# A change to a kernel

A Trainium2 kernel in Tile for eight cores. Each change is traced through the code before it is run; then its result is given, and at the end why.

## The inputs

From the reference program:

~~~python
kernel_name = 'mk_seq_postln_d1_jaxref_r4_1cc643'
_drawn_inputs = setup_float32
def setup_float32(seed: int=0):
    np.random.seed(seed)
    _w = jnp.asarray
    def _L0_attn_setup():
        import jax, jax.numpy as jnp
        import numpy as np
        B, T, C = (4, 512, 256)
        H = 16
        D = C // H
        key = jax.random.key(0)
        k1, k2, k3, k4, k5 = jax.random.split(key, 5)
        s = 0.02
        return {'x': jax.random.normal(k1, (B, T, C), dtype=jnp.float32), 'Wqkv': jax.random.normal(k2, (C, 3 * C), dtype=jnp.float32) * s, 'bqkv': jnp.zeros((3 * C,), dtype=jnp.float32), 'Wout': jax.random.normal(k3, (C, C), dtype=jnp.float32) * s, 'bout': jnp.zeros((C,), dtype=jnp.float32)}
    _L0_attn_in = _L0_attn_setup()
    def _L0_ffn_setup():
        import jax, jax.numpy as jnp
        import numpy as np
        D_IN, D_HID = (256, 1024)
        def _ternary(key, shape):
            return jax.random.randint(key, shape, -1, 2).astype(jnp.float32)
        def _tlin(x, w, s):
            return jnp.einsum('bsi,oi->bso', x, w) * s
        key = jax.random.key(0)
        ks = jax.random.split(key, 12)
        inv = lambda fan: 1.0 / np.sqrt(fan).astype(np.float32)
        return {'x': jax.random.normal(ks[0], (4, 512, D_IN), dtype=jnp.float32), 'w1_w': _ternary(ks[1], (D_HID, D_IN)), 'w1_s': jax.random.uniform(ks[2], (D_HID,), dtype=jnp.float32) * inv(D_IN), 'w2_w': _ternary(ks[3], (D_HID, D_IN)), 'w2_s': jax.random.uniform(ks[4], (D_HID,), dtype=jnp.float32) * inv(D_IN), 'h1_w': _ternary(ks[5], (D_HID, D_HID)), 'h1_s': jax.random.uniform(ks[6], (D_HID,), dtype=jnp.float32) * inv(D_HID), 'h2_w': _ternary(ks[7], (D_HID, D_HID)), 'h2_s': jax.random.uniform(ks[8], (D_HID,), dtype=jnp.float32) * inv(D_HID), 'w3_w': _ternary(ks[9], (D_IN, D_HID)), 'w3_s': jax.random.uniform(ks[10], (D_IN,), dtype=jnp.float32) * inv(D_HID)}
    _L0_ffn_in = _L0_ffn_setup()
    _d = {'L0_attn_x': _L0_attn_in['x'], 'L0_attn_Wqkv': _L0_attn_in['Wqkv'], 'L0_attn_bqkv': _L0_attn_in['bqkv'], 'L0_attn_Wout': _L0_attn_in['Wout'], 'L0_attn_bout': _L0_attn_in['bout'], 'L0_ffn_w1_w': _L0_ffn_in['w1_w'], 'L0_ffn_w1_s': _L0_ffn_in['w1_s'], 'L0_ffn_w2_w': _L0_ffn_in['w2_w'], 'L0_ffn_w2_s': _L0_ffn_in['w2_s'], 'L0_ffn_h1_w': _L0_ffn_in['h1_w'], 'L0_ffn_h1_s': _L0_ffn_in['h1_s'], 'L0_ffn_h2_w': _L0_ffn_in['h2_w'], 'L0_ffn_h2_s': _L0_ffn_in['h2_s'], 'L0_ffn_w3_w': _L0_ffn_in['w3_w'], 'L0_ffn_w3_s': _L0_ffn_in['w3_s']}
    _x0 = _d['L0_attn_x']
    _d['L0_attn_x'] = jax.random.normal(jax.random.fold_in(jax.random.key(0), 1), (16, 512, 256), dtype=_x0.dtype)
    del _x0
    return _d
def setup_float32(seed=0):
    import zlib
    import numpy as np
    out = dict(_drawn_inputs(seed))
    spreads = {'L0_attn_bqkv': (0.0, 0.1), 'L0_attn_bout': (0.0, 0.1)}
    factors = {'L0_attn_Wqkv': 4.786,
     'L0_ffn_w1_w': 8.0,
     'L0_ffn_w1_s': 8.0,
     'L0_ffn_w2_w': 8.0,
     'L0_ffn_w2_s': 8.0,
     'L0_ffn_h1_w': 8.0,
     'L0_ffn_h1_s': 8.0,
     'L0_ffn_h2_w': 8.0,
     'L0_ffn_h2_s': 8.0,
     'L0_ffn_w3_w': 8.0,
     'L0_ffn_w3_s': 8.0}
    for name, (base, spread) in spreads.items():
        noise = np.random.default_rng([zlib.crc32(name.encode()), seed]).standard_normal(out[name].shape)
        drawn = base * np.exp(spread * noise) if base else spread * noise
        out[name] = jnp.asarray(drawn.astype(out[name].dtype))
    for name, factor in factors.items():
        out[name] = (out[name] * factor).astype(out[name].dtype)
    return out
def setup_inputs():
    return {k: jnp.asarray(v).astype(jnp.bfloat16) for k, v in setup_float32(0).items()}
~~~

## The kernel

This version passes the check below.

~~~python
import concourse.tile as tile
from concourse import bass, masks, mybir
BF = mybir.dt.bfloat16
F32 = mybir.dt.float32
I32 = mybir.dt.int32
ACT = mybir.ActivationFunctionType
ALU = mybir.AluOpType
AX = mybir.AxisListType
GROUPS = [list(range(8))]
SAFE = (4.0 * 60.0) ** 2
def input_shard_spec():
    return {"L0_attn_x": (("core_a", "core_b", "hbm"), None, None)}
def run(*gens):
    gens = [g for g in gens if g is not None]
    while gens:
        for g in list(gens):
            try:
                next(g)
            except StopIteration:
                gens.remove(g)
def kernel(tc, ins, outs):
    nc = tc.nc
    out = outs[0]
    with (
        tc.sbuf_pool(name="const", bufs=1) as cp,
        tc.sbuf_pool(name="work", bufs=2) as wp,
        tc.psum_pool(name="ps_s", bufs=1) as ps_s,
        tc.psum_pool(name="ps_v", bufs=1) as ps_v,
        tc.psum_pool(name="ps_m", bufs=3) as ps_m,
    ):
        Kernel(nc, tc, ins, out, cp, wp, ps_s, ps_v, ps_m).build()
class Kernel:
    def __init__(self, nc, tc, ins, out, cp, wp, ps_s, ps_v, ps_m):
        self.nc, self.tc, self.ins, self.out = nc, tc, ins, out
        self.cp, self.wp, self.ps_s, self.ps_v, self.ps_m = cp, wp, ps_s, ps_v, ps_m
    def mm_bank(self, dtype=F32, cols=512):
        return self.ps_m.tile([128, cols], dtype, name="mm", tag="mm")
    def setup(self):
        nc, cp, ins = self.nc, self.cp, self.ins
        x = ins["L0_attn_x"].flatten_outer_dims() if hasattr(ins["L0_attn_x"], "flatten_outer_dims") else ins["L0_attn_x"][:, :, :].flatten_outer_dims()
        self.xT = cp.tile([128, 2, 1024], BF, name="xT")
        nc.sync.dma_start_transpose(self.xT[:], x)
        wqkv = cp.tile([128, 2, 768], BF, name="wqkv")
        nc.scalar.dma_start(out=wqkv[:], in_=ins["L0_attn_Wqkv"][:, :].rearrange("(k p) n -> p k n", p=128))
        rows = cp.tile([1, 32 * 32], BF, name="rows")
        nc.vector.memset(rows[:], 0.0)
        rv = rows[:].rearrange("o (h d) -> o h d", d=32)
        nc.vector.memset(rv[:, 16:32, 16:17], 1.0)
        b = ins["L0_attn_bqkv"]
        nc.scalar.dma_start(out=rv[:, :, 0:16], in_=b[0:512].rearrange("(o h d) -> o h d", o=1, d=16))
        bv = cp.tile([128, 256], BF, name="bv")
        nc.gpsimd.dma_start(out=bv[:], in_=b[512:768].partition_broadcast(128))
        self.bv = bv
        self.x_sb = cp.tile([128, 2, 4, 256], BF, name="x_sb")
        nc.scalar.dma_start(out=self.x_sb[:], in_=x.rearrange("(b t p) c -> p b t c", p=128, b=2))
        self.w1T = cp.tile([128, 2, 1024], BF, name="w1T")
        self.w2T = cp.tile([128, 2, 1024], BF, name="w2T")
        self.h1T = cp.tile([128, 8, 1024], BF, name="h1T")
        self.h2T = cp.tile([128, 8, 1024], BF, name="h2T")
        w3T = cp.tile([128, 8, 256], BF, name="w3T")
        for t, n in ((self.w1T, "w1_w"), (self.w2T, "w2_w"), (self.h1T, "h1_w"), (self.h2T, "h2_w"), (w3T, "w3_w")):
            nc.sync.dma_start_transpose(t[:], ins["L0_ffn_" + n][:, :])
        self.wout = cp.tile([128, 2, 256], BF, name="wout")
        nc.gpsimd.dma_start(out=self.wout[:], in_=ins["L0_attn_Wout"][:, :].rearrange("(k p) n -> p k n", p=128))
        bo = cp.tile([128, 256], BF, name="bo")
        nc.gpsimd.dma_start(out=bo[:], in_=ins["L0_attn_bout"][:].partition_broadcast(128))
        srow = cp.tile([32, 128], BF, name="srow")
        for i, n in enumerate(("w1_s", "w2_s", "h1_s", "h2_s")):
            nc.gpsimd.dma_start(out=srow[8 * i : 8 * i + 8, :], in_=ins["L0_ffn_" + n][:].rearrange("(m p) -> m p", p=128))
        s3 = cp.tile([128, 256], BF, name="s3")
        nc.gpsimd.dma_start(out=s3[:], in_=ins["L0_ffn_w3_s"][:].partition_broadcast(128))
        self.wqk = cp.tile([128, 2, 32, 32], BF, name="wqk")
        nc.vector.memset(self.wqk[:, 0, :, 16:32], 0.0)
        nc.vector.memset(self.wqk[:, 1, :, 16:32], 0.0)
        wv = wqkv[:].rearrange("p k (h d) -> p k h d", d=16)
        for k in range(2):
            nc.vector.tensor_copy(self.wqk[:, k, :, 0:16], wv[:, k, 0:32, :])
        self.wv = wqkv
        self.ident = cp.tile([128, 128], BF, name="ident")
        masks.make_identity(nc, self.ident[:])
        one = cp.tile([1, 1], BF, name="one")
        nc.vector.memset(one[:], 1.0)
        pb = self.mm_bank()
        for m in range(8):
            nc.tensor.matmul(pb[:, m : m + 1], lhsT=rows[:, m * 128 : m * 128 + 128], rhs=one[:], start=True, stop=True)
        self.bqk = cp.tile([128, 8], F32, name="bqk")
        nc.vector.tensor_copy(self.bqk[:], pb[:, 0:8])
        pt = self.mm_bank(BF, 1024)
        nc.tensor.transpose(pt[:, 0:32], srow[:], self.ident[0:32, 0:32])
        self.sc = cp.tile([128, 4, 8], F32, name="sc")
        nc.vector.tensor_copy(self.sc[:], pt[:, 0:32].rearrange("p (a m) -> p a m", a=4))
        self.half1 = cp.tile([128, 8], F32, name="half1")
        nc.vector.tensor_scalar(self.half1[:], self.sc[:, 0, :], 0.5, None, op0=ALU.mult)
        self.s12 = cp.tile([128, 8], F32, name="s12")
        nc.vector.tensor_tensor(self.s12[:], self.half1[:], self.sc[:, 1, :], op=ALU.mult)
        self.eps = cp.tile([128, 2], F32, name="eps")
        nc.gpsimd.memset(self.eps[:], -0.5)
        self.xb = cp.tile([128, 2, 4, 256], F32, name="xb")
        for bb in range(2):
            for t in range(4):
                nc.gpsimd.tensor_tensor(self.xb[:, bb, t, :], self.x_sb[:, bb, t, :], bo[:], op=ALU.add)
        self.w3s = cp.tile([128, 8, 256], BF, name="w3s")
        for k in range(8):
            nc.gpsimd.tensor_tensor(self.w3s[:, k, :], w3T[:, k, :], s3[:], op=ALU.mult)
        self.blk = cp.tile([128, 32], BF, name="blk")
        nc.gpsimd.memset(self.blk[:], 0.0)
        for j in range(4):
            nc.gpsimd.memset(self.blk[32 * j : 32 * j + 32, j : j + 1], 1.0)
        self.mx = cp.tile([128, 2, 4], F32, name="mx")
        self.qT = [cp.tile([128, 4, 2, 128], BF, name=f"qT{c}") for c in range(4)]
        self.kT = [cp.tile([128, 4, 2, 128], BF, name=f"kT{c}") for c in range(4)]
        self.vA = [[cp.tile([128, 16, 17], BF, name=f"vA{b}{c}") for c in range(4)] for b in range(2)]
        for b_ in range(2):
            for c in range(4):
                nc.gpsimd.memset(self.vA[b_][c][:, :, 16:17], 1.0)
        self.x1 = [cp.tile([128, 2, 256], BF, name=f"x1_{c}") for c in range(4)]
        self.x1T = [cp.tile([128, 2, 256], BF, name=f"x1T_{c}") for c in range(4)]
        self.every = [cp.tile([128, 8, 2, 256], BF, name=f"every{c}") for c in range(4)]
        self.oc = [cp.tile([128, 2, 256], BF, name=f"oc{c}") for c in range(4)]
    def qkv(self, c):
        nc = self.nc
        xv = self.xT[:].rearrange("p k (b t q) -> p k b t q", b=2, t=4)
        wq = self.wqk[:].rearrange("p k h d -> p k (h d)")
        for mp in range(4):
            ps = self.mm_bank()
            for i in range(2):
                m = 2 * mp + i
                for k in range(2):
                    nc.tensor.matmul(
                        ps[:, i * 256 : i * 256 + 256], lhsT=wq[:, k, m * 128 : m * 128 + 128], rhs=xv[:, k, :, c, :], start=k == 0, stop=k == 1
                    )
            for i in range(2):
                m = 2 * mp + i
                dst = (self.qT if m < 4 else self.kT)[c][:, m % 4, :, :]
                src = ps[:, i * 256 : i * 256 + 256].rearrange("p (b q) -> p b q", b=2)
                if i == 0:
                    nc.scalar.activation(dst, src, ACT.Identity, bias=self.bqk[:, m : m + 1])
                else:
                    nc.vector.tensor_scalar(dst, src, self.bqk[:, m : m + 1], None, op0=ALU.add)
        ps = self.mm_bank()
        for b in range(2):
            for k in range(2):
                nc.tensor.matmul(
                    ps[:, b * 256 : b * 256 + 256], lhsT=xv[:, k, b, c, :], rhs=self.wv[:, k, 512:768], start=k == 0, stop=k == 1
                )
        for b in range(2):
            nc.vector.tensor_tensor(
                self.vA[b][c][:, :, 0:16],
                ps[:, b * 256 : b * 256 + 256].rearrange("p (h d) -> p h d", d=16),
                self.bv[:].rearrange("p (h d) -> p h d", d=16),
                op=ALU.add,
            )
    def norms(self, c):
        nc = self.nc
        ps = self.mm_bank()
        for i, t in enumerate((self.qT, self.kT)):
            sq = self.wp.tile([128, 4, 256], BF, name="sq", tag="sq")
            flat = t[c][:].rearrange("p g b q -> p g (b q)")
            nc.vector.tensor_tensor(sq[:], flat, flat, op=ALU.mult)
            for g in range(4):
                nc.tensor.matmul(
                    ps[32 * g : 32 * g + 32, i * 256 : i * 256 + 256], lhsT=self.blk[:], rhs=sq[:, g, :], start=True, stop=True, tile_position=(0, 32 * g)
                )
        nc.vector.tensor_reduce(self.mx[:, :, c], ps[:].rearrange("p (i q) -> p i q", i=2), axis=AX.X, op=ALU.max)
    def check(self):
        nc, cp = self.nc, self.cp
        m2 = cp.tile([128, 2], F32, name="m2")
        nc.vector.tensor_reduce(m2[:], self.mx[:], axis=AX.X, op=ALU.max)
        pr = cp.tile([128, 1], F32, name="pr")
        nc.vector.tensor_tensor(pr[:], m2[:, 0:1], m2[:, 1:2], op=ALU.mult)
        ok = cp.tile([128, 1], BF, name="ok")
        nc.vector.tensor_scalar(ok[:], pr[:], SAFE, None, op0=ALU.is_le)
        ones = cp.tile([128, 1], BF, name="ones")
        nc.vector.memset(ones[:], 1.0)
        ps = self.mm_bank()
        nc.tensor.matmul(ps[0:1, 0:1], lhsT=ok[:], rhs=ones[:], start=True, stop=True)
        cnt = cp.tile([1, 1], I32, name="cnt")
        nc.vector.tensor_copy(cnt[:], ps[0:1, 0:1])
        return nc.values_load(cnt[0:1, 0:1], min_val=0, max_val=128)
    def true_max(self):
        nc, wp = self.nc, self.wp
        cm = wp.tile([128, 128], F32, name="cm", tag="cm", bufs=1)
        nc.gpsimd.memset(cm[:], 0.0)
        nc.gpsimd.affine_select(out=cm[:], in_=cm[:], pattern=[[-1, 128]], compare_op=ALU.is_ge, fill=-3.0e38, base=0, channel_multiplier=1)
        for t in range(4):
            for b in range(2):
                neg = wp.tile([128, 16], F32, name="neg", tag="neg")
                for h in range(16):
                    g, j = h // 4, h % 4
                    ps = self.mm_bank()
                    for kt in range(t + 1):
                        nc.tensor.matmul(
                            ps[:, kt * 128 : kt * 128 + 128],
                            lhsT=self.qT[t][32 * j : 32 * j + 32, g, b, :],
                            rhs=self.kT[kt][32 * j : 32 * j + 32, g, b, :],
                            start=True, stop=True, tile_position=(32 * j, 0),
                        )
                    s = wp.tile([128, 512], F32, name="s_row", tag="s_row", bufs=1)
                    if t:
                        nc.vector.tensor_copy(s[:, 0 : t * 128], ps[:, 0 : t * 128])
                    nc.vector.tensor_tensor(s[:, t * 128 : t * 128 + 128], ps[:, t * 128 : t * 128 + 128], cm[:], op=ALU.add)
                    nc.vector.tensor_reduce(neg[:, h : h + 1], s[:, 0 : t * 128 + 128], axis=AX.X, op=ALU.max, negate=True)
                wide = wp.tile([128, 4, 4, 32], BF, name="wide", tag="wide", bufs=1)
                nc.vector.memset(wide[:], 0.0)
                nc.vector.tensor_copy(wide[:, :, :, 16], neg[:].rearrange("p (g j) -> p g j", g=4))
                pt = self.mm_bank(BF, 1024)
                wf = wide[:].rearrange("p g j d -> p g (j d)")
                for g in range(4):
                    nc.tensor.transpose(pt[:, g * 128 : g * 128 + 128], wf[:, g, :], self.ident[:])
                nc.vector.tensor_tensor(
                    self.qT[t][:, :, b, :], self.qT[t][:, :, b, :], pt[:, 0:512].rearrange("p (g q) -> p g q", g=4), op=ALU.add
                )
    def attn(self, t):
        nc, wp = self.nc, self.wp
        yT = wp.tile([128, 2, 2, 128], BF, name="yT", tag="yT")
        for b in range(2):
            pT = []
            for kt in range(t + 1):
                p = wp.tile([128, 16, 128], BF, name="pT", tag="pT", bufs=8)
                pT.append(p)
                S = [self.ps_s.tile([128, 2, 512], F32, name=f"S{i}", tag=f"S{i}") for i in range(2)]
                for g in range(4):
                    for j in range(4):
                        nc.tensor.matmul(
                            S[j // 2][:, j % 2, g * 128 : g * 128 + 128],
                            lhsT=self.kT[kt][32 * j : 32 * j + 32, g, b, :],
                            rhs=self.qT[t][32 * j : 32 * j + 32, g, b, :],
                            start=True, stop=True, tile_position=(32 * j, 0),
                        )
                for i in range(2):
                    pv = p[:, 8 * i : 8 * i + 8, :]
                    nc.scalar.activation(pv.rearrange("p h q -> p (h q)"), S[i][:].rearrange("p j n -> p (j n)"), ACT.Exp, scale=0.25)
                    if kt == t:
                        nc.gpsimd.affine_select(out=pv, in_=pv, pattern=[[0, 8], [1, 128]], compare_op=ALU.is_ge, fill=0.0, base=0, channel_multiplier=-1)
                    yield
            acc = self.ps_v.tile([128, 16, 17], F32, name="acc", tag="acc")
            for j in range(4):
                for g in range(4):
                    h = 4 * g + j
                    for kt in range(t + 1):
                        nc.tensor.matmul(acc[:, h, :], lhsT=pT[kt][:, 4 * j + g, :], rhs=self.vA[b][kt][:, h, :], start=kt == 0, stop=kt == t)
            rec = wp.tile([128, 16], F32, name="rec", tag="rec")
            nc.vector.reciprocal(rec[:], acc[:, :, 16])
            y = wp.tile([128, 16, 16], BF, name="y", tag="y")
            nc.vector.tensor_tensor(y[:], acc[:, :, 0:16], rec[:].unsqueeze(2).to_broadcast([128, 16, 16]), op=ALU.mult)
            pt = self.mm_bank(BF, 1024)
            yf = y[:].rearrange("p h d -> p (h d)")
            for k in range(2):
                nc.tensor.transpose(pt[:, k * 128 : k * 128 + 128], yf[:, k * 128 : k * 128 + 128], self.ident[:])
            nc.vector.tensor_copy(yT[:, :, b, :], pt[:, 0:256].rearrange("p (k q) -> p k q", k=2))
            yield
        po = self.mm_bank()
        for b in range(2):
            for k in range(2):
                nc.tensor.matmul(po[:, b * 256 : b * 256 + 256], lhsT=yT[:, k, b, :], rhs=self.wout[:, k, :], start=k == 0, stop=k == 1)
        self.layernorm(po, self.xb[:, :, t, :], self.x1[t])
        pt = self.mm_bank(BF, 1024)
        for b in range(2):
            for k in range(2):
                nc.tensor.transpose(pt[:, k * 256 + b * 128 : k * 256 + b * 128 + 128], self.x1[t][:, b, k * 128 : k * 128 + 128], self.ident[:])
        nc.vector.tensor_copy(self.x1T[t][:].rearrange("p k n -> p (k n)"), pt[:, 0:512])
        yield
    def layernorm(self, ps, res, dst):
        nc, wp = self.nc, self.wp
        z = wp.tile([128, 2, 256], F32, name="z", tag="z")
        st = wp.tile([128, 2, 6], F32, name="st", tag="st")
        ag = wp.tile([128, 2, 2], F32, name="ag", tag="ag")
        ve = wp.tile([128, 2], F32, name="ve", tag="ve")
        rs = wp.tile([128, 2], F32, name="rs", tag="rs")
        nc.vector.tensor_tensor(z[:], ps[:].rearrange("p (b n) -> p b n", b=2), res, op=ALU.add)
        for b in range(2):
            nc.vector.bn_stats(st[:, b, :], z[:, b, :])
            nc.vector.bn_aggr(ag[:, b, :], st[:, b, :])
        nc.gpsimd.tensor_scalar(ve[:], ag[:, :, 1], 1e-5, None, op0=ALU.add)
        nc.gpsimd.tensor_tensor(rs[:], ve[:], self.eps[:], op=ALU.pow)
        for b in range(2):
            nc.vector.tensor_scalar(dst[:, b, :], z[:, b, :], ag[:, b, 0:1], rs[:, b : b + 1], op0=ALU.subtract, op1=ALU.mult)
    def ffn1(self, c):
        nc, wp = self.nc, self.wp
        self.h0 = wp.tile([128, 8, 256], BF, name="h0", tag="h0", bufs=1)
        for m in range(8):
            ps = self.mm_bank()
            for i, w in enumerate((self.w1T, self.w2T)):
                for k in range(2):
                    nc.tensor.matmul(ps[:, i * 256 : i * 256 + 256], lhsT=w[:, k, m * 128 : m * 128 + 128], rhs=self.x1T[c][:, k, :], start=k == 0, stop=k == 1)
            th = wp.tile([128, 256], F32, name="th", tag="th")
            nc.scalar.activation(th[:], ps[:, 0:256], ACT.Tanh, scale=self.half1[:, m : m + 1])
            a = wp.tile([128, 256], F32, name="a", tag="a")
            nc.vector.scalar_tensor_tensor(a[:], th[:], 1.0, ps[:, 0:256], op0=ALU.add, op1=ALU.mult)
            nc.vector.scalar_tensor_tensor(self.h0[:, m, :], ps[:, 256:512], self.s12[:, m : m + 1], a[:], op0=ALU.mult, op1=ALU.mult)
            yield
    def hidden(self, src, w, si):
        nc, wp = self.nc, self.wp
        dst = wp.tile([128, 8, 256], BF, name="hh", tag=f"hh{si}", bufs=1)
        for mp in range(4):
            ps = self.mm_bank()
            for i in range(2):
                m = 2 * mp + i
                for k in range(8):
                    nc.tensor.matmul(ps[:, i * 256 : i * 256 + 256], lhsT=w[:, k, m * 128 : m * 128 + 128], rhs=src[:, k, :], start=k == 0, stop=k == 7)
            for i in range(2):
                m = 2 * mp + i
                nc.scalar.activation(dst[:, m, :], ps[:, i * 256 : i * 256 + 256], ACT.Gelu, scale=self.sc[:, si, m : m + 1])
        return dst
    def gelus(self, c):
        self.hg = self.hidden(self.hidden(self.h0, self.h1T, 2), self.h2T, 3)
    def last(self, c):
        nc = self.nc
        hg = self.hg
        ps = self.mm_bank()
        for b in range(2):
            for k in range(8):
                nc.tensor.matmul(ps[:, b * 256 : b * 256 + 256], lhsT=hg[:, k, b * 128 : b * 128 + 128], rhs=self.w3s[:, k, :], start=k == 0, stop=k == 7)
        self.layernorm(ps, self.x1[c][:], self.oc[c])
        ev = self.every[c]
        cc = self.cc
        inc = cc.remote_dma_broadcast_einops(ev[:], self.oc[c][:], remote_sem=cc.sems[c], repeat="R p b f -> S p R b f")
        cc.wait_inc(cc.sems[c], inc, acquire=[ev[:]])
        nc.sync.dma_start(
            out=self.out.rearrange("r (t p) f -> t p r f", p=128)[c],
            in_=ev[:].rearrange("p r b f -> p (r b) f"),
        )
    def build(self):
        nc, tc = self.nc, self.tc
        self.setup()
        for c in range(4):
            self.qkv(c)
            self.norms(c)
        safe = self.check()
        with tc.If(safe < 128):
            self.true_max()
        with tc.manual_schedule(engines={mybir.EngineType.Activation}):
            run(self.attn(0))
            run(self.ffn1(0), self.attn(1))
            with tc.collective(replica_groups=GROUPS, shared_outs=[e[:] for e in self.every], sems=4) as cc:
                self.cc = cc
                for c in range(4):
                    self.gelus(c)
                    self.last(c)
                    if c < 3:
                        run(self.ffn1(c + 1), self.attn(c + 2) if c < 2 else None)
~~~

## The check

Each version is built for the chip and then run in the instruction-level simulator with its race detector on. The run must end, and the outputs must be finite and agree with the reference within bounds. A version can fail by a data race, a semaphore race, a deadlock, NaN or inf, wrong values, a read of memory that it has not written, or a refusal by the build. The simulator fills memory that was never written with NaN and refuses most reads of bytes that still belong to an earlier tile. Tile gives a tile its slot at its first write; tiles of one tag take their slots in the order in which the code first writes them, while other ready work may be reordered; a deadlock over slots is found when the kernel is built.

## Change 1, to the kernel above

~~~diff
--- before.py
+++ after.py
@@ -62,10 +62,13 @@
             nc.sync.dma_start_transpose(t[:], ins["L0_ffn_" + n][:, :])
         self.wout = cp.tile([128, 2, 256], BF, name="wout")
         nc.gpsimd.dma_start(out=self.wout[:], in_=ins["L0_attn_Wout"][:, :].rearrange("(k p) n -> p k n", p=128))
-        bo = cp.tile([128, 256], BF, name="bo")
-        nc.gpsimd.dma_start(out=bo[:], in_=ins["L0_attn_bout"][:].partition_broadcast(128))
-        srow = cp.tile([32, 128], BF, name="srow")
-        for i, n in enumerate(("w1_s", "w2_s", "h1_s", "h2_s")):
+        self.bo = cp.tile([1, 256], BF, name="bo")
+        nc.gpsimd.dma_start(out=self.bo[:], in_=ins["L0_attn_bout"][:].rearrange("(o n) -> o n", o=1))
+        s12 = cp.tile([128, 2, 1024], BF, name="s12")
+        nc.gpsimd.dma_start(out=s12[:, 0, :], in_=ins["L0_ffn_w1_s"][:].partition_broadcast(128))
+        nc.gpsimd.dma_start(out=s12[:, 1, :], in_=ins["L0_ffn_w2_s"][:].partition_broadcast(128))
+        srow = cp.tile([16, 128], BF, name="srow")
+        for i, n in enumerate(("h1_s", "h2_s")):
             nc.gpsimd.dma_start(out=srow[8 * i : 8 * i + 8, :], in_=ins["L0_ffn_" + n][:].rearrange("(m p) -> m p", p=128))
         s3 = cp.tile([128, 256], BF, name="s3")
         nc.gpsimd.dma_start(out=s3[:], in_=ins["L0_ffn_w3_s"][:].partition_broadcast(128))
@@ -86,27 +89,20 @@
         self.bqk = cp.tile([128, 8], F32, name="bqk")
         nc.vector.tensor_copy(self.bqk[:], pb[:, 0:8])
         pt = self.mm_bank(BF, 1024)
-        nc.tensor.transpose(pt[:, 0:32], srow[:], self.ident[0:32, 0:32])
-        self.sc = cp.tile([128, 4, 8], F32, name="sc")
-        nc.vector.tensor_copy(self.sc[:], pt[:, 0:32].rearrange("p (a m) -> p a m", a=4))
-        self.half1 = cp.tile([128, 8], F32, name="half1")
-        nc.vector.tensor_scalar(self.half1[:], self.sc[:, 0, :], 0.5, None, op0=ALU.mult)
-        self.s12 = cp.tile([128, 8], F32, name="s12")
-        nc.vector.tensor_tensor(self.s12[:], self.half1[:], self.sc[:, 1, :], op=ALU.mult)
+        nc.tensor.transpose(pt[:, 0:16], srow[:], self.ident[0:16, 0:16])
+        self.sc = cp.tile([128, 2, 8], F32, name="sc")
+        nc.vector.tensor_copy(self.sc[:], pt[:, 0:16].rearrange("p (a m) -> p a m", a=2))
         self.eps = cp.tile([128, 2], F32, name="eps")
         nc.gpsimd.memset(self.eps[:], -0.5)
-        self.xb = cp.tile([128, 2, 4, 256], F32, name="xb")
-        for bb in range(2):
-            for t in range(4):
-                nc.gpsimd.tensor_tensor(self.xb[:, bb, t, :], self.x_sb[:, bb, t, :], bo[:], op=ALU.add)
+        self.ones_row = cp.tile([1, 128], BF, name="ones_row")
+        nc.vector.memset(self.ones_row[:], 1.0)
+        self.s12, self.s3, self.w3T = s12, s3, w3T
         self.w3s = cp.tile([128, 8, 256], BF, name="w3s")
-        for k in range(8):
-            nc.gpsimd.tensor_tensor(self.w3s[:, k, :], w3T[:, k, :], s3[:], op=ALU.mult)
-        self.blk = cp.tile([128, 32], BF, name="blk")
+        self.blk = cp.tile([128, 4], BF, name="blk")
         nc.gpsimd.memset(self.blk[:], 0.0)
         for j in range(4):
             nc.gpsimd.memset(self.blk[32 * j : 32 * j + 32, j : j + 1], 1.0)
-        self.mx = cp.tile([128, 2, 4], F32, name="mx")
+        self.nrm = cp.tile([128, 4, 64], F32, name="nrm")
         self.qT = [cp.tile([128, 4, 2, 128], BF, name=f"qT{c}") for c in range(4)]
         self.kT = [cp.tile([128, 4, 2, 128], BF, name=f"kT{c}") for c in range(4)]
         self.vA = [[cp.tile([128, 16, 17], BF, name=f"vA{b}{c}") for c in range(4)] for b in range(2)]
@@ -117,6 +113,15 @@
         self.x1T = [cp.tile([128, 2, 256], BF, name=f"x1T_{c}") for c in range(4)]
         self.every = [cp.tile([128, 8, 2, 256], BF, name=f"every{c}") for c in range(4)]
         self.oc = [cp.tile([128, 2, 256], BF, name=f"oc{c}") for c in range(4)]
+    def scale_up(self):
+        nc = self.nc
+        for i, w in enumerate((self.w1T, self.w2T)):
+            for k in range(2):
+                nc.vector.tensor_tensor(w[:, k, :], w[:, k, :], self.s12[:, i, :], op=ALU.mult)
+    def scale_down(self):
+        nc = self.nc
+        for k in range(8):
+            nc.gpsimd.tensor_tensor(self.w3s[:, k, :], self.w3T[:, k, :], self.s3[:], op=ALU.mult)
     def qkv(self, c):
         nc = self.nc
         xv = self.xT[:].rearrange("p k (b t q) -> p k b t q", b=2, t=4)
@@ -129,14 +134,13 @@
                     nc.tensor.matmul(
                         ps[:, i * 256 : i * 256 + 256], lhsT=wq[:, k, m * 128 : m * 128 + 128], rhs=xv[:, k, :, c, :], start=k == 0, stop=k == 1
                     )
-            for i in range(2):
-                m = 2 * mp + i
-                dst = (self.qT if m < 4 else self.kT)[c][:, m % 4, :, :]
-                src = ps[:, i * 256 : i * 256 + 256].rearrange("p (b q) -> p b q", b=2)
-                if i == 0:
-                    nc.scalar.activation(dst, src, ACT.Identity, bias=self.bqk[:, m : m + 1])
-                else:
-                    nc.vector.tensor_scalar(dst, src, self.bqk[:, m : m + 1], None, op0=ALU.add)
+            dst = (self.qT if mp < 2 else self.kT)[c][:, 2 * (mp % 2) : 2 * (mp % 2) + 2, :, :].rearrange("p g b q -> p g (b q)")
+            src = ps[:].rearrange("p (g n) -> p g n", g=2)
+            if mp % 2 == 0 and c < 3:
+                for i in range(2):
+                    nc.scalar.activation(dst[:, i, :], src[:, i, :], ACT.Identity, bias=self.bqk[:, 2 * mp + i : 2 * mp + i + 1])
+            else:
+                nc.vector.tensor_tensor(dst, src, self.bqk[:, 2 * mp : 2 * mp + 2].unsqueeze(2).to_broadcast([128, 2, 256]), op=ALU.add)
         ps = self.mm_bank()
         for b in range(2):
             for k in range(2):
@@ -154,29 +158,35 @@
         nc = self.nc
         ps = self.mm_bank()
         for i, t in enumerate((self.qT, self.kT)):
-            sq = self.wp.tile([128, 4, 256], BF, name="sq", tag="sq")
-            flat = t[c][:].rearrange("p g b q -> p g (b q)")
-            nc.vector.tensor_tensor(sq[:], flat, flat, op=ALU.mult)
+            sq = self.wp.tile([128, 4, 2, 128], BF, name="sq", tag=f"sq{i}")
+            (nc.vector if i == 0 else nc.gpsimd).tensor_tensor(sq[:], t[c][:], t[c][:], op=ALU.mult)
             for g in range(4):
-                nc.tensor.matmul(
-                    ps[32 * g : 32 * g + 32, i * 256 : i * 256 + 256], lhsT=self.blk[:], rhs=sq[:, g, :], start=True, stop=True, tile_position=(0, 32 * g)
-                )
-        nc.vector.tensor_reduce(self.mx[:, :, c], ps[:].rearrange("p (i q) -> p i q", i=2), axis=AX.X, op=ALU.max)
+                for b in range(2):
+                    o = b * 32 + i * 16 + 4 * g
+                    nc.tensor.matmul(ps[:, o : o + 4], lhsT=sq[:, g, b, :], rhs=self.blk[:], start=True, stop=True)
+        nc.vector.tensor_copy(self.nrm[:, c, :], ps[:, 0:64])
     def check(self):
         nc, cp = self.nc, self.cp
-        m2 = cp.tile([128, 2], F32, name="m2")
-        nc.vector.tensor_reduce(m2[:], self.mx[:], axis=AX.X, op=ALU.max)
-        pr = cp.tile([128, 1], F32, name="pr")
+        m1 = cp.tile([128, 32], F32, name="m1")
+        nc.vector.tensor_reduce(m1[:], self.nrm[:].rearrange("p c (b n) -> p n (c b)", b=2), axis=AX.X, op=ALU.max)
+        idf = cp.tile([128, 128], F32, name="idf")
+        nc.gpsimd.tensor_copy(idf[:], self.ident[:])
+        pt = self.mm_bank()
+        for i in range(2):
+            nc.tensor.transpose(pt[0:16, i * 128 : i * 128 + 128], m1[:, 16 * i : 16 * i + 16], idf[:])
+        m2 = cp.tile([16, 2], F32, name="m2")
+        nc.vector.tensor_reduce(m2[:], pt[0:16, 0:256].rearrange("p (i n) -> p i n", i=2), axis=AX.X, op=ALU.max)
+        pr = cp.tile([16, 1], F32, name="pr")
         nc.vector.tensor_tensor(pr[:], m2[:, 0:1], m2[:, 1:2], op=ALU.mult)
-        ok = cp.tile([128, 1], BF, name="ok")
+        ok = cp.tile([16, 1], BF, name="ok")
         nc.vector.tensor_scalar(ok[:], pr[:], SAFE, None, op0=ALU.is_le)
         ones = cp.tile([128, 1], BF, name="ones")
         nc.vector.memset(ones[:], 1.0)
         ps = self.mm_bank()
-        nc.tensor.matmul(ps[0:1, 0:1], lhsT=ok[:], rhs=ones[:], start=True, stop=True)
+        nc.tensor.matmul(ps[0:1, 0:1], lhsT=ok[:], rhs=ones[0:16, :], start=True, stop=True)
         cnt = cp.tile([1, 1], I32, name="cnt")
         nc.vector.tensor_copy(cnt[:], ps[0:1, 0:1])
-        return nc.values_load(cnt[0:1, 0:1], min_val=0, max_val=128)
+        return nc.values_load(cnt[0:1, 0:1], min_val=0, max_val=16)
     def true_max(self):
         nc, wp = self.nc, self.wp
         cm = wp.tile([128, 128], F32, name="cm", tag="cm", bufs=1)
@@ -218,18 +228,18 @@
             for kt in range(t + 1):
                 p = wp.tile([128, 16, 128], BF, name="pT", tag="pT", bufs=8)
                 pT.append(p)
-                S = [self.ps_s.tile([128, 2, 512], F32, name=f"S{i}", tag=f"S{i}") for i in range(2)]
-                for g in range(4):
-                    for j in range(4):
-                        nc.tensor.matmul(
-                            S[j // 2][:, j % 2, g * 128 : g * 128 + 128],
-                            lhsT=self.kT[kt][32 * j : 32 * j + 32, g, b, :],
-                            rhs=self.qT[t][32 * j : 32 * j + 32, g, b, :],
-                            start=True, stop=True, tile_position=(32 * j, 0),
-                        )
                 for i in range(2):
+                    S = self.ps_s.tile([128, 2, 512], F32, name=f"S{i}", tag=f"S{i}")
+                    for g in range(4):
+                        for j in (2 * i, 2 * i + 1):
+                            nc.tensor.matmul(
+                                S[:, j % 2, g * 128 : g * 128 + 128],
+                                lhsT=self.kT[kt][32 * j : 32 * j + 32, g, b, :],
+                                rhs=self.qT[t][32 * j : 32 * j + 32, g, b, :],
+                                start=True, stop=True, tile_position=(32 * j, 0),
+                            )
                     pv = p[:, 8 * i : 8 * i + 8, :]
-                    nc.scalar.activation(pv.rearrange("p h q -> p (h q)"), S[i][:].rearrange("p j n -> p (j n)"), ACT.Exp, scale=0.25)
+                    nc.scalar.activation(pv.rearrange("p h q -> p (h q)"), S[:].rearrange("p j n -> p (j n)"), ACT.Exp, scale=0.25)
                     if kt == t:
                         nc.gpsimd.affine_select(out=pv, in_=pv, pattern=[[0, 8], [1, 128]], compare_op=ALU.is_ge, fill=0.0, base=0, channel_multiplier=-1)
                     yield
@@ -252,8 +262,9 @@
         po = self.mm_bank()
         for b in range(2):
             for k in range(2):
-                nc.tensor.matmul(po[:, b * 256 : b * 256 + 256], lhsT=yT[:, k, b, :], rhs=self.wout[:, k, :], start=k == 0, stop=k == 1)
-        self.layernorm(po, self.xb[:, :, t, :], self.x1[t])
+                nc.tensor.matmul(po[:, b * 256 : b * 256 + 256], lhsT=yT[:, k, b, :], rhs=self.wout[:, k, :], start=k == 0, stop=False)
+            nc.tensor.matmul(po[:, b * 256 : b * 256 + 256], lhsT=self.ones_row[:], rhs=self.bo[:], start=False, stop=True)
+        self.layernorm(po, self.x_sb[:, :, t, :], self.x1[t])
         pt = self.mm_bank(BF, 1024)
         for b in range(2):
             for k in range(2):
@@ -278,16 +289,18 @@
     def ffn1(self, c):
         nc, wp = self.nc, self.wp
         self.h0 = wp.tile([128, 8, 256], BF, name="h0", tag="h0", bufs=1)
-        for m in range(8):
-            ps = self.mm_bank()
+        for mp in range(4):
+            ps = [self.mm_bank(), self.mm_bank()]
             for i, w in enumerate((self.w1T, self.w2T)):
-                for k in range(2):
-                    nc.tensor.matmul(ps[:, i * 256 : i * 256 + 256], lhsT=w[:, k, m * 128 : m * 128 + 128], rhs=self.x1T[c][:, k, :], start=k == 0, stop=k == 1)
-            th = wp.tile([128, 256], F32, name="th", tag="th")
-            nc.scalar.activation(th[:], ps[:, 0:256], ACT.Tanh, scale=self.half1[:, m : m + 1])
-            a = wp.tile([128, 256], F32, name="a", tag="a")
-            nc.vector.scalar_tensor_tensor(a[:], th[:], 1.0, ps[:, 0:256], op0=ALU.add, op1=ALU.mult)
-            nc.vector.scalar_tensor_tensor(self.h0[:, m, :], ps[:, 256:512], self.s12[:, m : m + 1], a[:], op0=ALU.mult, op1=ALU.mult)
+                for n in range(2):
+                    m = 2 * mp + n
+                    for k in range(2):
+                        nc.tensor.matmul(ps[i][:, n * 256 : n * 256 + 256], lhsT=w[:, k, m * 128 : m * 128 + 128], rhs=self.x1T[c][:, k, :], start=k == 0, stop=k == 1)
+            th = wp.tile([128, 512], F32, name="th", tag="th")
+            nc.scalar.activation(th[:], ps[0][:], ACT.Tanh, scale=0.5)
+            a = wp.tile([128, 512], F32, name="a", tag="a")
+            nc.vector.scalar_tensor_tensor(a[:], th[:], 1.0, ps[0][:], op0=ALU.add, op1=ALU.mult)
+            nc.vector.scalar_tensor_tensor(self.h0[:, 2 * mp : 2 * mp + 2, :].rearrange("p m n -> p (m n)"), ps[1][:], 0.5, a[:], op0=ALU.mult, op1=ALU.mult)
             yield
     def hidden(self, src, w, si):
         nc, wp = self.nc, self.wp
@@ -303,7 +316,7 @@
                 nc.scalar.activation(dst[:, m, :], ps[:, i * 256 : i * 256 + 256], ACT.Gelu, scale=self.sc[:, si, m : m + 1])
         return dst
     def gelus(self, c):
-        self.hg = self.hidden(self.hidden(self.h0, self.h1T, 2), self.h2T, 3)
+        self.hg = self.hidden(self.hidden(self.h0, self.h1T, 0), self.h2T, 1)
     def last(self, c):
         nc = self.nc
         hg = self.hg
@@ -322,15 +335,24 @@
         )
     def build(self):
         nc, tc = self.nc, self.tc
+        act = {mybir.EngineType.Activation}
         self.setup()
+        with tc.manual_schedule(engines=act):
+            self.qkv(0)
+            first = self.attn(0)
+            for c in range(1, 4):
+                next(first, None)
+                self.qkv(c)
+            run(first)
+        self.scale_up()
         for c in range(4):
-            self.qkv(c)
             self.norms(c)
         safe = self.check()
-        with tc.If(safe < 128):
+        with tc.If(safe < 16):
             self.true_max()
-        with tc.manual_schedule(engines={mybir.EngineType.Activation}):
             run(self.attn(0))
+        self.scale_down()
+        with tc.manual_schedule(engines=act):
             run(self.ffn1(0), self.attn(1))
             with tc.collective(replica_groups=GROUPS, shared_outs=[e[:] for e in self.every], sems=4) as cc:
                 self.cc = cc
~~~

### Trace

1. Hunks in order.
 - setup loads: `bo` becomes `[1, 256]`; new `s12` `[128, 2, 1024]` BF; `srow` becomes `[16, 128]`.
 - setup constants: `sc` `[128, 2, 8]`; `half1`, small `s12` and `xb` go; `ones_row` is new; `blk` becomes `[128, 4]`; `mx` becomes `nrm` `[128, 4, 64]`.
 - New `scale_up` (Vector, in place on `w1T`, `w2T`) and `scale_down` (GpSimd, `w3s`).
 - `qkv`: evacuation two blocks at a time.
 - `norms`: tags `sq0`, `sq1`; 16 matmuls into 64 columns.
 - `check`: `m1`, `idf`, two fp32 transposes, limit 16.
 - `attn`: one S tile per half; `bout` added by a K=1 matmul.
 - `ffn1`: two mm banks per trip; `th` and `a` 512 wide.
 - `build`: `attn(0)` before the check and again inside the `If`.

2. Scaling of the gate weights. `w1T[:, k, :]` is `[128, 1024]` with outputs on the free axis, and `s12[:, 0, :]` is `w1_s` broadcast over partitions, so indices match. Weights are -8, 0 or 8, so the bf16 products are exact. Old: `0.5*s1*s2*u2*(1+tanh(0.5*s1*u1))*u1`. New: `ps[1]*0.5*a` with `a=(th+1)*ps[0]`. These are equal. The DMA transpose writes `w1T` before `scale_up`, which precedes every `ffn1`; Tile tracks those dependencies.

3. Does `sc` still reach the right rows? `srow` rows 0..7 hold `h1_s`, 8..15 hold `h2_s`; the transpose gives `pt[:, 0:16]`, an even count of bf16 elements. `hidden(..., 0)` and `hidden(..., 1)` match.

4. `qkv`, trips mp=0, 1, 3. mp=0: q groups 0..1, bias columns 0..1. mp=1: q groups 2..3, columns 2..3. mp=3: k groups 2..3, columns 6..7. `src` is `[128, 2, 256]` and so is `dst`. The Vector add has one PSUM input, which is legal.

5. `norms`. For i=0, g=0, b=0, o=0; for i=1, g=3, b=1, o=32+16+12=60, ending at 64. All 64 columns are written before `tensor_copy(self.nrm[:, c, :], ps[:, 0:64])`. Each matmul is a complete group, so one start clearing the bank's bits loses nothing. GpSimd reads only SBUF here.

6. `check`. In `p c (b n) -> p n (c b)`, c steps 64 and b steps 32, so they merge to step 32, count 8. `m1` column is 16i+4g+j, hence each transpose yields 16 heads by 128. `idf` is fp32, like `m1`, and `pt` is F32. `ok` has 16 rows, `ones[0:16, :]` matches K=16, and the count is 16 when every head is safe.

7. Can the early `attn(0)` produce inf? q elements have deviation near 16·0.02·4.786=1.53, so squared norms average near 37 over 16 terms. The product of maxima is far under 57600, and Exp arguments stay below 60. Finite, and the `If` body is not expected to run.

8. PSUM. S0 and S1 take two banks each, `acc` one, mm three: eight. In `attn`, j=2i goes to bank 0 of its S and j=2i+1 to bank 1, so two row tiles never share a bank. `ffn1` takes two of three mm slots and drops both before its yield. In `attn` no mm bank is held over a yield. The first generator's `next` calls give Exp S0, Exp S1, then the b=0 product, each after `qkv(0)` has written the tiles for c=0. Inside the `manual_schedule` regions Activation order equals code order, and mm order does so throughout, so no slot inversion shows.

9. The bias matmul: `ones_row` `[1, 128]` by `bo` `[1, 256]`, start False after k=0,1 of the same b. For b=1, k=0 clears bits of the bank, but b=0 has already taken its last addition. Its row group overlaps the K=128 matmuls' rows. Residual `x_sb[:, :, t, :]` is `[128, 2, 256]`. Values agree.

10. Space. Removed: `xb`, 8192 B. Added: `s12` 4096, wider `th` and `a` 4096, second `sq` tag 4096, and `nrm`, `idf`, `ones_row`, `m1`. Net growth is near 6 KiB, so the sum is formed in bytes per partition.
 Const:
 - xT 4096, wqkv 3072, rows 2048, bv 512, x_sb 4096: 13824.
 - w1T, w2T 8192; h1T, h2T 32768; w3T 4096: 58880.
 - wout 1024, bo 512, s12 4096, srow 256, s3 512: 65280.
 - wqk 4096, ident 256, w3s 4096, nrm 1024, ones_row 256: 75008.
 - qT, kT 16384; vA 8·544=4352; x1, x1T 8192: 103936.
 - every 32768, oc 4096: 140800.
 - m1 128, idf 512, bqk 32, sc 64, and one, eps, blk, m2, pr, ok, ones, cnt at 38 B: 141574.
 Work:
 - sq0, sq1 8192; pT 8·4096=32768; yT 2048; y 1024; z 4096: 48128.
 - h0 4096, hh0 and hh1 8192, th 4096, a 4096: 68608.
 - s_row 2048, wide 1024, cm 512, neg 128, rec 128, st 96, ag 32, ve and rs 32: 72608.
 Total: 214182 B before any padding.

11. The limit. The Trainium skill's SBUF page gives 224 KiB active less 16 KiB descriptor scratch, about 208 KiB or 212992 B. The total passes it by 1190 B, more with padding. The passing code under the same count: const 141574 − 4096 + 32 + 32 + 64 + 8192 + 56 − 992 − 256 − 128 − 512 = 143966 and work 72608 − 8192 = 64416, together 208382 B, which fits. So the passing code and the limit agree, and the new version crosses it.

12. Could sharing save it? Const tiles have distinct names and bufs=1, and work tags each keep their slots; both pools are open to the end of `kernel`. `xT` or `wqkv` going dead gives nothing to another tag in the printed code. The limit is stated only as approximate and the margin is small.

13. Weighing. Arithmetic, indices, PSUM rules and ordering close. The fault found is space: two pools of about 209.2 KiB against about 208. It would be met at build, before any run. The forecast is a refusal for want of SBUF, with doubt only over the exact size of the reserve.

Verdict before the run: the build refuses it (chance of passing: 30 in 100).

### Result

The version was refused by the build.

~~~text
ValueError: Not enough space for pool "work" with 71.0625 kb per partition, max_allocated=0 in MemoryType.SB. There was 69.375 kb per partition left
Pool allocated at kernel.py:34
~~~

## Trying a fix

Steps 10 and 11 found this: the pool "work", 72608 B there, is 71.0625 KiB padded against 69.375 left after "const", so 1728 B must go. `s_row`, used only in `true_max`, has the 2048 B of one `th` slot; sharing that tag suffices.

~~~diff
--- before.py
+++ after.py
@@ -206,5 +206,5 @@
                             start=True, stop=True, tile_position=(32 * j, 0),
                         )
-                    s = wp.tile([128, 512], F32, name="s_row", tag="s_row", bufs=1)
+                    s = wp.tile([128, 512], F32, name="s_row", tag="th")
                     if t:
                         nc.vector.tensor_copy(s[:, 0 : t * 128], ps[:, 0 : t * 128])
~~~

Dropping the tag `s_row` takes 2 KiB off "work": 69.0625 KiB against 69.375 left, a margin of 320 B. Both users of tag `th` are `[128, 512]` F32 with two slots. Every `s_row` has its last read inside the `If`, before `ffn1` writes a `th`, so no cycle over slots follows. The small margin and faults hidden by the refusal remain the risk. Chance of passing: 82 in 100.

The patched version passed the check.

The run confirms that the excess was the fault and that sharing `tag="th"` cures it; the patched version was not run on a chip. All of the change is kept. `s_row` loses its own storage and, with `bufs=1` gone, rotates over the two `th` slots, so later `th` tiles reuse its bytes. One slot for `a` would free another 2048 B at the cost of its rotation; no run tested that.

## Why change 1 failed

The message gives the rule that decides the case: a pool must fit in what earlier pools leave. In SBUF, without `offset=`, a tag's slots each take its largest tile, rounded up to 32 B, and tags share nothing with each other.

The change added 8192 B to the work pool: `tag=f"sq{i}"` made a second two-slot tag, and `th` and `a` doubled in width. `const` shrank by only 2392 B net, although `xb` went. Before the change one `sq` tag and the narrower `th` and `a` kept the sum near 208382 B before padding.

On a chip. The build refuses this version, so no program exists and nothing reaches a chip.

The trace in hindsight. The forecast of a refusal was right. Steps 10 and 11 decided it, and both hold: 214182 B against about 208 KiB, with the passing code at 208382 B under the same count.

One clause of step 1 is too wide: in `qkv` only the Vector branch empties two blocks at once, while for even `mp` with `c < 3` each `nc.scalar.activation` still takes one block. This has no bearing on the refusal.

Step 11 gave the 1190 B excess as "more with padding"; rounding tiles to 32 B gives 141792 B for const. With 71040 B left, that implies about 212832 B in all, 160 B under the skill page's approximate 208 KiB.

The result settles the doubt of steps 12 and 13 over the exact limit. Steps 2 to 9 found no other fault, and the patched version passes the check, which agrees with them.

To carry over. When a change splits a multi-slot tag into two or widens tiles under a rotating tag, round each slot's bytes up to 32 B, multiply by slots for each tag, and compare both pools' sum with the roughly 208 KiB per partition, setting removed tiles against added ones.
